# A change to a kernel

A Trainium2 kernel in raw Bass. Each change is traced through the code before it is run; then its result is given, and at the end why.

## The inputs

The reference program's inputs, by name, type and shape:

~~~text
x: float32 [1250, 768]
src: int32 [41250]
dst: int32 [41250]
edge_type_34: int32 [41250]
L0_gnn_norm_g: float32 [768]
L0_gnn_norm_b: float32 [768]
L0_gnn_W1: float32 [768, 768]
L0_gnn_a_src1: float32 [4, 192]
L0_gnn_a_dst1: float32 [4, 192]
L0_gnn_b1: float32 [768]
L0_gnn_W2: float32 [768, 192]
L0_gnn_a_src2: float32 [2, 96]
L0_gnn_a_dst2: float32 [2, 96]
L0_gnn_b2: float32 [192]
L0_gnn_Wu: float32 [960, 768]
L0_gnn_bu: float32 [768]
L1_gnn_W_rel: float32 [34, 768, 768]
L1_gnn_W_root: float32 [768, 768]
L1_gnn_b_rgcn: float32 [768]
L1_gnn_W_gcn: float32 [768, 768]
L1_gnn_b_gcn: float32 [768]
~~~

## The kernel

This version passes the check below. Parts that the changes do not touch are left out, as marked.

~~~python
from contextlib import ExitStack
import concourse.bass as bass
from concourse import mybir
ALU = mybir.AluOpType
ACT = mybir.ActivationFunctionType
AX = mybir.AxisListType
F32, F32R, F16, BF16, I32 = (mybir.dt.float32, mybir.dt.float32r, mybir.dt.float16,
                             mybir.dt.bfloat16, mybir.dt.int32)
ABSMAX = bass.bass_isa.ReduceOp.absmax
P = 128
def cdiv(a, b):
    return -(-a // b)
def program(nc, x, src, dst, etype, norm_g, norm_b, W1, a_src1, a_dst1, b1, W2, a_src2, a_dst2, b2,
            Wu, bu, W_rel, W_root, b_rgcn, W_gcn, b_gcn, out):
    N, D = x.shape
    E = src.shape[0]
    R = W_rel.shape[0]
    H1, C1 = a_src1.shape
    H2, C2 = a_src2.shape
    D2 = H2 * C2
    NT = cdiv(N, P)
    KT = D // P
    LAST = N - (NT - 1) * P
# ... lines 24 to 26 left out
    def rows(n):
        return LAST if n == NT - 1 else P
    EP = max(p for p in range(1, P + 1) if E % p == 0)
    EC = E // EP
    UT = 4
    UE = UT * P
    UNITS = (E + NT * UE) // UE
    ET = UNITS * UT
    CW = N + R
    BANK = 512
    CBANKS = [(a, min(a + BANK, CW)) for a in range(0, CW, BANK)]
    NBANKS = [(a, min(a + BANK, N)) for a in range(0, N, BANK)]
    HALVES = 2
    CH = D // HALVES
    ctx = ExitStack()
    with ctx:
        def sb(name, shape, dt):
            return ctx.enter_context(nc.sbuf_tensor(name, shape, dt))
        def sem(name):
            return ctx.enter_context(nc.semaphore(name))
        bank = [ctx.enter_context(nc.psum_tensor(f"bank{i}", [P, BANK], F32)) for i in range(8)]
        A0 = 0
        B0 = A0 + NT * CW * 4
        H0 = B0 + NT * N * 4
        M0 = H0 + NT * H1 * (C1 + 1) * 4
        V0 = M0 + NT * N * 2
        VSIZE = 22656
        arena = sb("arena", [P, (V0 + VSIZE) // 4], F32)
        def view(at, shape, dt=F32, parts=P):
            n = 1
            for s in shape:
                n *= s
            size = n * (2 if dt in (F16, BF16) else 4)
            assert at % 4 == 0 and size % 4 == 0 and at + size <= V0 + VSIZE, (at, size)
            v = arena[0:parts, at // 4:(at + size) // 4]
            if dt != F32:
                v = v.bitcast(dt)
            if len(shape) == 2:
                v = v.rearrange("p (a b) -> p a b", a=shape[0])
            elif len(shape) == 3:
                v = v.rearrange("p (a b c) -> p a b c", a=shape[0], b=shape[1])
            return v
        ident = sb("ident", [P, P], F32)
        ones = sb("ones", [P, P], F32)
        tri = sb("tri", [P, P], F32)
        iota = sb("iota", [P, N], F16)
        zeros = sb("zeros", [P, P], F16)
        src_s = sb("src_s", [P, ET], F32)
        dst_s = sb("dst_s", [P, ET], F32)
        typ_s = sb("typ_s", [P, ET], F32)
# ... lines 77 to 87 left out
        W2a = sb("W2a", [P, KT, 2 * H2], F32)
# ... lines 89 to 91 left out
        zz = sb("zz", [P, NT, H1], F32)
        lmax = sb("lmax", [P, NT, H1], F32)
# ... lines 94 to 103 left out
        small = sb("small", [P, 8 * NT], F32)
        credit = sb("credit", [P, 8], F32)
# ... lines 106 to 117 left out
        x1_dram = nc.dram_tensor("x1_dram", (N, D), F32, kind="Internal").ap()
        ia = [A0]
        def ix(shape, dt=F32):
# ... lines 121 to 123 left out
            v = view(ia[0], shape, dt, EP)
            ia[0] += n * 4
            return v
        src_i, dst_i, typ_i, tmp_i = (ix([EC], I32) for _ in range(4))
        src_f, typ_f, dloc_f, dbk_f, lane_f, tile_f, pos_f = (ix([EC]) for _ in range(7))
# ... lines 129 to 135 stand in the diff
        TILE = 5000
        wkA = A0 + NT * D * 4
        ring = [view(wkA + TILE * i, [N]) for i in range(4)]
        assert wkA + 4 * TILE <= B0
        h2 = view(A0, [NT, H2, C2 + 1])
        out2 = view(A0 + NT * H2 * (C2 + 1) * 4, [NT, D2])
        xnT = view(B0, [KT, N])
        cT = view(B0, [NT, N])
        xs = view(H0, [NT, D])
        h1a = view(H0, [NT, H1, C1 + 1])
        o1T = view(H0, [KT, N])
        W1s = view(M0, [KT, D])
# ... lines 148 to 156 stand in the diff
        W2s = view(V0, [KT, D2])
        bc1 = view(V0 + 4608, [N])
        bcL = view(V0 + 4608 + TILE, [N])
        diag = view(V0 + 4608 + 2 * TILE, [NT, P])
        iota_i = view(V0, [N], I32)
        prod2 = ring[0][:, 0:D2]
        a2s = view(V0 + 19728, [D2])
# ... lines 164 to 170 stand in the diff
        Wuo = view(M0 + KT * D * 4, [H2, D], F32, C2)
        XH = view(H0, [KT, N], F16)
        XL = view(H0 + KT * N * 2, [KT, N], F16)
        WB = KT * CH * 4
        w_raw = [view(A0 + i * WB, [KT, CH]) for i in range(2)]
        w_hi = [view(A0 + 2 * WB + i * WB, [KT, CH], F16) for i in range(2)]
# ... lines 177 to 188 left out
        idx_loaded, x_loaded, w1_loaded, w2_loaded, vec_loaded = (sem(n) for n in (
# ... lines 190 to 196 left out
        w1a_ready = sem("w1a_ready")
        xnT_psum, xnT_ready = sem("xnT_psum"), sem("xnT_ready")
# ... lines 199 to 205 stand in the diff
        cnt_psum, cnt_copied = sem("cnt_psum"), sem("cnt_copied")
        counts_ready, mask_ready, h_ones = sem("counts_ready"), sem("mask_ready"), sem("h_ones")
        rel_inv_ready, rel_inv_stored = sem("rel_inv_ready"), sem("rel_inv_stored")
        deg_ready, deg_sqrt = sem("deg_ready"), sem("deg_sqrt")
        cT_psum, cT_ready = sem("cT_psum"), sem("cT_ready")
        row_loaded = sem("row_loaded")
        a2_loaded, w2a_ready = sem("a2_loaded"), sem("w2a_ready")
        class Gat:
            def __init__(g, name, H, C, s, h, res, brow):
# ... lines 215 to 217 left out
                g.max, g.lk, g.t, g.ex = sem(f"{name}_max"), sem(f"{name}_lk"), sem(f"{name}_t"), sem(f"{name}_ex")
                g.p, g.pv, g.out = sem(f"{name}_p"), sem(f"{name}_pv"), sem(f"{name}_out")
            def acc(g, b, r, lo=0, hi=None):
                at = (b % g.per) * (g.C + 1)
                return bank[b // g.per][0:r, at + lo:at + (g.C + 1 if hi is None else hi)]
        gat1 = Gat("gat1", H1, C1, s1, h1a, out1, row_a)
        gat2 = Gat("gat2", H2, C2, s2, h2, out2, b2row)
        o1T_psum, o1T_ready = sem("o1T_psum"), sem("o1T_ready")
# ... lines 226 to 232 stand in the diff
        x1_stored = [sem("x1_stored0"), sem("x1_stored1")]
        w_loaded = [sem("w_loaded0"), sem("w_loaded1")]
# ... lines 235 to 243 left out
        wg_loaded, hT_psum, hT_ready, xw_psum, xw_ready = (sem(n) for n in (
            "wg_loaded", "hT_psum", "hT_ready", "xw_psum", "xw_ready"))
# ... lines 246 to 251 stand in the diff
        SUMS = 5
        YB = 4
        PER = cdiv(UNITS, 2 * (PAIRS - 2))
        AGG_PAIRS = UNITS // (2 * PER)
# ... lines 256 to 271 left out
        class Count:
            def __init__(self, s):
                self.s, self.n = s, 0
            def add(self, ins, k=1):
# ... lines 276 to 280 left out
        def _(sp):
            for t, v in ((dst, dst_i), (src, src_i), (etype, typ_i)):
                sp.dma_start(v, t.rearrange("(p c) -> p c", p=EP)).then_inc(idx_loaded, 16)
            full = (NT - 1) * P
            sp.dma_start(xs[:, 0:NT - 1, :], x[0:full, :].rearrange("(n p) d -> p n d", p=P)).then_inc(x_loaded, 16)
            sp.dma_start(xs[0:LAST, NT - 1, :], x[full:N, :]).then_inc(x_loaded, 16)
            sp.dma_start(W1s, W1.rearrange("(k p) o -> p k o", p=P)).then_inc(w1_loaded, 16)
            sp.dma_start(row_a[:, :], b1.partition_broadcast(P)).then_inc(row_loaded, 16)
            sp.wait_ge(counts_ready, 1)
            sp.dma_start(W2s, W2.rearrange("(k p) o -> p k o", p=P)).then_inc(w2_loaded, 16)
            for t, v in ((a_src2, a2s), (a_dst2, a2d)):
                sp.dma_start(v, t.rearrange("h c -> (h c)").partition_broadcast(P)).then_inc(a2_loaded, 16)
            sp.dma_start(b2row, b2.partition_broadcast(P)).then_inc(a2_loaded, 16)
# ... lines 294 to 296 left out
            sp.wait_ge(gat1.out, H1)
            sp.dma_start(row_a[:, :], bu.partition_broadcast(P)).then_inc(row_loaded, 16)
            sp.wait_ge(gat2.max, NT * H2)
            sp.dma_start(Wux, Wu[0:D, :].rearrange("(k p) o -> p k o", p=P)).then_inc(wu_loaded, 16)
            sp.dma_start(Wuo, Wu[D:D + D2, :].rearrange("(k p) o -> p k o", p=C2)).then_inc(wu_loaded, 16)
# ... lines 302 to 315 stand in the diff
            for i in range(YB):
                sp.dma_start(credit_dram[i:i + 1, :], ones[0:1, 0:16]).then_inc(y_stored[i], 16)
            W_rel_v = W_rel.rearrange("r (k p) o -> p r k o", p=P)
            W_root_v = W_root.rearrange("(k p) o -> p k o", p=P)
            def load(q, i, j):
                o = slice(q * CH, (q + 1) * CH)
# ... lines 322 to 348 left out
            for n in range(NT):
# ... lines 350 to 352 left out
                sp.dma_start(x1t[n % 2][0:r, :], x1_dram[n * P:n * P + r, :]).then_inc(x1_loaded[n % 2], 16)
# ... lines 354 to 357 left out
            sp.dma_start(out[(NT - 1) * P:N, :], ot[(NT - 1) % 2][0:LAST, :]).then_inc(out_stored[(NT - 1) % 2], 16)
# ... lines 359 to 361 left out
        def _(pool):
            n = Count(pool_seq)
            nc.gpsimd.iota(iota_i, pattern=[[1, N]], base=0, channel_multiplier=0).then_inc(iota_ready, 1)
            nc.gpsimd.memset(ones[:, :], 1.0).then_inc(const_ready, 1)
            nc.gpsimd.memset(zeros[:, :], 0.0).then_inc(const_ready, 1)
# ... lines 367 to 376 left out
            pool.wait_ge(xnT_psum, len(NBANKS) * KT)
            nc.gpsimd.memset(h1a[:, :, :, C1:C1 + 1], 1.0).then_inc(h_ones, 1)
            pool.wait_ge(o1T_psum, len(NBANKS) * KT)
            nc.gpsimd.memset(h2[:, :, :, C2:C2 + 1], 1.0).then_inc(h_ones, 1)
# ... lines 381 to 387 left out
            def weigh(u):
                nc.gpsimd.tensor_copy(idx_now[:, 0, :], idx_w[:, bass.ds(u * UT, UT)]).then_inc(idx_copied, 1)
                pool.wait_ge(idx_copied, u + 1)
                pool.nop(nofuse=True)
                for t in range(UT):
                    nc.gpsimd.indirect_dma_start(
                        out=w_now[:, t:t + 1], out_offset=None, in_=w_dram,
                        in_offset=bass.IndirectOffsetOnAxis(ap=idx_now[:, 0, t:t + 1], axis=0)).then_inc(w_loaded_now[t], 16)
                for t in range(UT):
                    pool.wait_ge(w_loaded_now[t], (u + 1) * 16)
                nc.gpsimd.tensor_copy(w_s[:, bass.ds(u * UT, UT)], w_now[:, :]).then_inc(edge_w, 1)
                pool.wait_ge(edge_w, u + 1)
            def gather(q, i, m, c):
                V, place, _ = unit(q, i, m, c)
                pool.wait_ge(e_hi, V * UT + UT)
                nc.gpsimd.tensor_copy(idx_now[:, place, :], idx_y[:, bass.ds((i * m + c) * UT, UT)]).then_inc(idx_copied, 1)
                pool.wait_ge(idx_copied, V + 1 + UNITS)
# ... lines 405 to 411 left out
            def stored(q):
                for i in range(YB):
                    pool.wait_ge(y_stored[i], 16 * ((q + 1) * R * NT // YB + 1))
# ... lines 415 to 441 left out
        def _(act):
# ... lines 443 to 453 left out
            for g in range(len(NBANKS)):
                a, b = NBANKS[g]
                for k in range(KT):
                    act.wait_ge(xnT_psum, g * KT + k + 1)
                    nc.scalar.activation(xnT[:, k, a:b], bank[(g * KT + k) % 6][:, 0:b - a], ACT.Identity,
                                         bias=bcol[:, k:k + 1], scale=gcol[:, k:k + 1]).then_inc(xnT_ready, 1)
            act.wait_ge(s1_psum, 1)
            act.wait_ge(const_ready, 7)
            w = 2 * H1
# ... lines 463 to 475 stand in the diff
            nc.scalar.copy(typ_s[:, :], bank[2][:, 0:ET]).then_inc(sorted_ready, 1)
            act.wait_ge(units_ready, 1)
            nc.scalar.copy(credit[:, 0:1], ones[:, 0:1]).then_inc(cnt_copied, len(CBANKS))
            with act.Fori(0, UNITS) as u:
                b = act.value_load(unit_bucket[0:1, bass.ds(u, 1)], min_val=0, max_val=NT - 1)
# ... lines 481 to 484 left out
            for c in range(NT):
                for g, (a, b) in enumerate(NBANKS):
                    i = c * len(NBANKS) + g
                    act.wait_ge(cT_psum, i + 1)
                    nc.scalar.copy(cT[0:rows(c), c, a:b], bank[i % 6][0:rows(c), 0:b - a]).then_inc(cT_ready, 1)
            act.wait_ge(deg_ready, 1)
            nc.scalar.activation(dsq[:, :], deg[:, :], ACT.Sqrt).then_inc(deg_sqrt, 1)
            def gat(g):
                def row(i, dst):
                    act.wait_ge(g.bc_psum, i + 1)
                    for j, (a, b) in enumerate(NBANKS):
                        ins = nc.scalar.copy(dst[:, a:b], bank[5 + j][:, 0:b - a])
                    ins.then_inc(g.bc, 1)
                for h in range(g.H):
                    if h:
                        act.wait_ge(g.max, NT * h)
                    row(h, bc1)
                def leaky(i):
# ... lines 503 to 544 stand in the diff
                    i = j * len(NBANKS) + g
                    act.wait_ge(o2T_psum, i + 1)
                    nc.scalar.copy(o2T[:, j, a:b], bank[i][0:C2, 0:b - a]).then_inc(o2T_ready, 1)
            def x1_high(n):
                r = rows(n)
                act.wait_ge(x1T_psum, n + 1)
                for j in range(2):
                    k0, k1 = (0, 4) if j == 0 else (4, KT)
                    ins = nc.scalar.activation(XH[:, k0:k1, n * P:n * P + r],
# ... lines 554 to 560 stand in the diff
                    act.wait_ge(y_psum, n - 1)
                for j in range(2):
                    k0, k1 = (0, 4) if j == 0 else (4, KT)
# ... lines 564 to 569 stand in the diff
                    x1_high(n - 1)
            x1_high(NT - 1)
            def high(q, i, j):
                c = wslot(q, j)
                act.wait_ge(w_scaled, step(q, i, j) + 1)
                nc.scalar.activation(w_hi[c], w_raw[c], ACT.Copy, scale=wscale[:, c:c + 1]).then_inc(w_hi_ready, 1)
            def edge_high(q, i, m, c):
                V, place, uses = unit(q, i, m, c)
                for t in range(UT):
                    act.wait_ge(g_loaded[place * UT + t], (uses + 1) * 16)
                    act.wait_ge(e_sum, V * UT + t + 1)
                    nc.scalar.activation(agg_hi[:, t, :], graw[place * UT + t], ACT.Copy,
                                         scale=w_s[:, bass.ds((i * m + c) * UT + t, 1)]).then_inc(e_hi, 1)
            def copy_out(q, i, j, n):
# ... lines 584 to 591 left out
                nc.scalar.activation(to, bank[n % RB][0:r, 0:CH], ACT.Copy, scale=winv[0:r, c:c + 1]).then_inc(r_copied, 1)
# ... lines 593 to 597 left out
            nc.scalar.copy(credit[:, 1:2], ones[:, 0:1]).then_inc(e_hi, 2 * UT)
# ... lines 599 to 601 left out
            for q in range(HALVES):
                one_step(q, 0, -1, False)
                high(q, 0, 1)
                if q:
                    act.wait_ge(edge_w, UNITS)
# ... lines 607 to 621 left out
            def xw_out(n):
                r = rows(n)
                for q in range(HALVES):
                    act.wait_ge(xw_psum, HALVES * n + q + 1)
                    nc.scalar.activation(hs[0:r, n, q * CH:(q + 1) * CH], bank[2 + 2 * (n % 2) + q][0:r, 0:CH], ACT.Copy,
                                         scale=dinv[0:r, n:n + 1]).then_inc(xw_ready, 1)
            for n in range(NT):
                r = rows(n)
                act.wait_ge(hT_psum, n + 1)
                if n >= 2:
                    act.wait_ge(xw_psum, HALVES * (n - 1))
# ... lines 633 to 644 left out
        def _(dve):
            seq = Count(dve_seq)
            def after(ins):
                dve.wait_ge(dve_seq, seq.add(ins))
# ... lines 649 to 659 left out
            for n in range(NT):
                r = rows(n)
                nc.vector.tensor_scalar(xs[0:r, n, :], xs[0:r, n, :], mv[0:r, n, 0:1], rstd[0:r, n:n + 1],
                                        ALU.subtract, ALU.mult).then_inc(xn_ready, 1)
# ... lines 664 to 684 left out
            nc.vector.tensor_copy(tot, scan[:, :, EC - 1]).then_inc(part_tot, 1)
            dve.wait_ge(part_psum, 1)
# ... lines 687 to 694 left out
            for k in range(NT):
                after(nc.vector.scalar_tensor_tensor(scan[:, k, :], scan[:, k, :], base[0:EP, k:k + 1], ohb[:, k, :],
                                                     ALU.add, ALU.mult))
                if k:
                    after(nc.vector.tensor_tensor(scan[:, 0, :], scan[:, 0, :], scan[:, k, :], ALU.add))
            after(nc.vector.tensor_copy(dst_i, scan[:, 0, :]))
            after(nc.vector.tensor_scalar(tmp_i, dst_i, P - 1, None, ALU.bitwise_and))
# ... lines 702 to 728 stand in the diff
            after(nc.vector.scalar_tensor_tensor(bt_f, bt_f, float(P), dst_s[:, :], ALU.mult, ALU.add))
            after(nc.vector.scalar_tensor_tensor(bt_f, bt_f, float(R), typ_s[:, :], ALU.mult, ALU.add))
            after(nc.vector.tensor_scalar(idx_w[:, :], bt_f, 0.0, None, ALU.max))
            with dve.Fori(0, UNITS // 2) as i:
# ... lines 733 to 743 stand in the diff
            for b in range(NT - 1, 0, -1):
                after(nc.vector.tensor_tensor(counts[:, b, :], counts[:, b, :], counts[:, b - 1, :], ALU.subtract))
# ... lines 746 to 755 left out
            dve.wait_ge(h_ready, NT * HALVES)
            for b in range(NT):
                nc.vector.tensor_scalar(mask[:, b, :], counts[:, b, 0:N], 0.0, -BIG, ALU.is_equal,
                                        ALU.mult).then_inc(mask_ready, 1)
            dve.wait_ge(deg_ready, 1)
            def rsqrt(r, sq, v):
                after(nc.vector.reciprocal(r, sq))
                after(nc.vector.tensor_tensor(v, v, r, ALU.mult))
                after(nc.vector.tensor_tensor(v, v, r, ALU.mult))
                after(nc.vector.tensor_scalar(v, v, -0.5, 1.5, ALU.mult, ALU.add))
# ... lines 766 to 780 stand in the diff
                def spread(colv):
                    if nd[0]:
                        dve.wait_ge(g.bc_psum, nd[0])
                    nd[0] += 1
                    nc.vector.tensor_tensor(diag, ident[:, :].unsqueeze(1).broadcast_to([P, NT, P]),
                                            colv.unsqueeze(2).broadcast_to([P, NT, P]), ALU.mult).then_inc(g.diag, 1)
# ... lines 787 to 797 left out
                dve.wait_ge(g.max, NT * g.H)
# ... lines 799 to 801 left out
                g_src, g_dst = g.s[:, :, 0:g.H], g.s[:, :, g.H:2 * g.H]
                after(nc.vector.tensor_tensor(z, g_dst, l, ALU.subtract))
                after(nc.vector.scalar_tensor_tensor(l, g_dst, SLOPE, l, ALU.mult, ALU.subtract))
                after(nc.vector.tensor_scalar(mx[:, :, 0:g.H], g_src, SLOPE, None, ALU.mult))
                def minus(i):
# ... lines 807 to 814 stand in the diff
                                                   ring[i % 4][0:r, :], ALU.add, ALU.max).then_inc(g.t, 1)
                def normalise(h):
                    dve.wait_ge(g.pv, NT * (h + 1))
                    for b in range(NT):
                        r = rows(b)
                        ins = nc.vector.reciprocal(rden[0:r, b:b + 1], g.acc(b, r, g.C))
                    after(ins)
                    for b in range(NT):
                        r = rows(b)
                        at = slice(h * g.C, (h + 1) * g.C)
                        ins = nc.vector.scalar_tensor_tensor(g.res[0:r, b, at], g.acc(b, r, 0, g.C), rden[0:r, b:b + 1],
# ... lines 826 to 831 stand in the diff
                    r = rows(c)
                    if (i + 1) % NT:
                        minus(i + 1)
                    dve.wait_ge(g.ex, i + 1)
# ... lines 836 to 848 stand in the diff
                r = rows(n)
                dve.wait_ge(x1_hi, n + 1)
# ... lines 851 to 857 left out
            def layernorm(y, r, n, sem_var, sem_std, done_):
# ... lines 859 to 862 left out
                nc.vector.tensor_scalar(rstd[0:r, c], mv[0:r, n, 1:2], EPS, None, ALU.add).then_inc(sem_var, 1)
                dve.wait_ge(sem_std, n + 1)
                rsqrt(small[0:r, c], sd[0:r, c], rstd[0:r, c])
                nc.vector.tensor_scalar(y[0:r, :], y[0:r, :], mv[0:r, n, 0:1], small[0:r, c],
                                        ALU.subtract, ALU.mult).then_inc(done_, 1)
# ... lines 868 to 881 stand in the diff
                if n:
                    x1_low(n - 1)
            x1_low(NT - 1)
            def prepare(q, i, j):
# ... lines 886 to 903 left out
                nc.vector.scalar_tensor_tensor(w_lo[c], w_raw[c], wscale[:, c:c + 1], w_hi[c],
                                               ALU.mult, ALU.subtract).then_inc(w_lo_ready, 1)
            def edge_low(q, i, m, c):
                V, place, _ = unit(q, i, m, c)
                for t in range(UT):
                    at = bass.ds((i * m + c) * UT + t, 1)
# ... lines 910 to 912 left out
                    nc.vector.scalar_tensor_tensor(agg_lo[:, t, :], graw[place * UT + t], w_s[:, at],
                                                   agg_hi[:, t, :].bitcast(F32), ALU.mult, ALU.subtract).then_inc(e_lo, 1)
            def edge_add(q, i, m, c):
# ... lines 916 to 920 left out
                nc.vector.tensor_tensor(hs_flat[:, o], hs_flat[:, o], bank[SUMS + place][:, 0:CH], ALU.add).then_inc(e_added, 1)
            nc.vector.memset(credit[:, 4:5], 0.0).then_inc(e_lo, 2 * UT)
            nc.vector.memset(credit[:, 5:6], 0.0).then_inc(e_added, 2)
# ... lines 924 to 970 left out
        def _(pe):
            pe.wait_ge(const_ready, 7)
            for g, (a, b) in enumerate(NBANKS):
                pe.wait_ge(xn_ready, cdiv(b, P))
                for k in range(KT):
# ... lines 976 to 978 left out
                    for n in range(a // P, cdiv(b, P)):
                        r = rows(n)
                        ins = nc.tensor.transpose(bank[i % 6][:, n * P - a:n * P - a + r], xs[0:r, n, k * P:(k + 1) * P],
# ... lines 982 to 987 stand in the diff
                r = rows(n)
                for k in range(KT):
# ... lines 990 to 1023 stand in the diff
            ins.then_inc(cnt_psum, len(CBANKS) + 1)
            with pe.Fori(0, UNITS // 2) as i:
                for jj in range(2):
                    u = i * 2 + jj
                    for j, (lo, hi) in enumerate(CBANKS):
# ... lines 1029 to 1037 left out
            pe.wait_ge(cnt_copied, (UNITS + 1) * len(CBANKS))
            for c in range(NT):
                for g, (a, b) in enumerate(NBANKS):
# ... lines 1041 to 1047 left out
                    ins.then_inc(cT_psum, 1)
            pe.wait_ge(cT_ready, NT * len(NBANKS))
            def gat(g, ones_wait):
                nb = [0]
                def row():
                    pe.wait_ge(g.diag, nb[0] + 1)
                    if nb[0]:
                        pe.wait_ge(g.bc, nb[0])
                    nb[0] += 1
                    flat = diag.rearrange("p n q -> p (n q)")
                    for j, (a, b) in enumerate(NBANKS):
                        ins = nc.tensor.matmul(bank[5 + j][:, 0:b - a], ones[:, :], flat[:, a:b], start=True, stop=True)
                    ins.then_inc(g.bc_psum, 1)
# ... lines 1061 to 1069 stand in the diff
                            pe.wait_ge(g.out, h)
                        rc = rows(c)
                        for b in range(NT):
                            r = rows(b)
                            ins = nc.tensor.matmul(g.acc(b, r), ring[(h * NT + c) % 4][0:rc, b * P:b * P + r],
# ... lines 1075 to 1080 stand in the diff
                for k in range(KT):
                    i = g * KT + k
                    if i >= 6:
                        pe.wait_ge(o1T_ready, i - 5)
                    for n in range(a // P, cdiv(b, P)):
                        r = rows(n)
                        ins = nc.tensor.transpose(bank[i % 6][:, n * P - a:n * P - a + r], out1[0:r, n, k * P:(k + 1) * P],
# ... lines 1088 to 1101 stand in the diff
                    pe.wait_ge(h2_ready, n - 3)
                for k in range(KT):
# ... lines 1104 to 1109 stand in the diff
            pe.wait_ge(gat2.out, H2)
            pe.wait_ge(gat2.bc, 3 * H2)
            for j in range(H2):
                for g, (a, b) in enumerate(NBANKS):
                    i = j * len(NBANKS) + g
# ... lines 1115 to 1119 left out
            pe.wait_ge(o2T_ready, H2 * len(NBANKS))
            def x1_turn(n):
                r = rows(n)
                pe.wait_ge(x1_ready, n + 1)
                if n:
                    pe.wait_ge(x1_lo, n)
                for k in range(KT):
# ... lines 1127 to 1143 stand in the diff
                    o = slice(q * CH, (q + 1) * CH)
                    acc = bank[2 + 2 * (n % 2) + q][0:r, 0:CH]
                    for k in range(KT):
                        nc.tensor.matmul(acc, xT[n % 2][:, k, 0:r], Wux[:, k, o], start=(k == 0), stop=False)
                    for j in range(H2):
# ... lines 1149 to 1194 left out
            pe.wait_ge(e_added, HALVES * UNITS + 2)
            pe.wait_ge(r_copied, STEPS * NT)
            pe.wait_ge(wg_loaded, 16)
            def xw(n):
                r = rows(n)
                pe.wait_ge(hT_ready, n + 1)
                if n >= 2:
                    pe.wait_ge(xw_ready, HALVES * (n - 1))
# ... lines 1203 to 1218 left out
            pe.wait_ge(xw_ready, HALVES * NT)
# ... lines 1220 to 1251 left out
~~~

## The check

Each version is built for the chip and then run in the instruction-level simulator with its race detector on. The run must end, and the outputs must be finite and agree with the reference within bounds. A version can fail by a data race, a semaphore race, a deadlock, NaN or inf, wrong values, a read of memory that it has not written, or a refusal by the build. The simulator fills memory that was never written with NaN and refuses most reads of bytes that still belong to an earlier tile.

## Change 1, to the kernel above

~~~diff
--- before.py
+++ after.py
@@ -129,7 +129,9 @@
         ohb = ix([NT, EC])
         scan = ix([NT, EC])
         ones_e = ix([EC])
-        assert ia[0] <= B0
+        oh_t = ohb[:, :, :].rearrange("p b c -> p (b c)").bitcast(F16)
+        bu_f, bt_f = (view(ia[0] + 4 * k, [n]) for k, n in ((0, UNITS), (UNITS, ET)))
+        assert ia[0] + 4 * (UNITS + ET) <= B0
         counts = view(A0, [NT, CW])
         countsf = view(A0, [NT * CW])
         out1 = view(A0, [NT, D])
@@ -148,9 +150,10 @@
         a1s = view(M0 + KT * D * 4, [D])
         a1d = view(M0 + KT * D * 4 + D * 4, [D])
         mask = view(M0, [NT, N], BF16)
-        NL = 5
-        oh_l = view(V0, [NL, 3, P], F16)
-        oh_t = view(V0 + NL * 3 * P * 2, [NL, ET], F16)
+        NL = 15
+        oh_l = view(V0, [NL, 4, P], F16)
+        oh_t = oh_t[:, 0:NL * ET].rearrange("p (s t) -> p s t", s=NL)
+        assert EC % NL == 0 and NL * 4 * P * 2 <= 18432
         oh_s = view(V0, [2 * UT, CW], F16)
         oh_d = view(V0 + 2 * UT * CW * 2, [2 * UT, P], F16)
         prod = view(V0 + 18432, [D])
@@ -164,7 +167,8 @@
         a2d = view(V0 + 19728 + 4 * D2, [D2])
         b2row = view(V0 + 19728 + 8 * D2, [D2])
         o2T = view(A0 + NT * H2 * (C2 + 1) * 4 + NT * D2 * 4, [H2, N], F32, C2)
-        xt = [view(wkA + i * D * 4, [D]) for i in range(2)]
+        xt = [view(at, [D]) for at in (wkA, wkA + D * 4, V0, V0 + D * 4)]
+        XB = len(xt)
         xT = [view(wkA + (2 + i) * D * 4, [KT, P]) for i in range(2)]
         yt = [view(wkA + (4 + i) * D * 4, [D]) for i in range(2)]
         Wux = view(M0, [KT, D])
@@ -199,7 +203,7 @@
         s1_psum, s1_ready = sem("s1_psum"), sem("s1_ready")
         h_psum, h_ready = sem("h_psum"), sem("h_ready")
         part_tot, part_psum = sem("part_tot"), sem("part_psum")
-        oh_ready, oh_free = sem("oh_ready"), sem("oh_free")
+        oh_lane, oh_ready, oh_fields, oh_free = (sem(n) for n in ("oh_lane", "oh_ready", "oh_fields", "oh_free"))
         sort_psum, sorted_ready = sem("sort_psum"), sem("sorted_ready")
         units_ready = sem("units_ready")
         cnt_oh = sem("cnt_oh")
@@ -226,7 +230,7 @@
         h2_psum, h2_ready, s2_psum, s2_ready = sem("h2_psum"), sem("h2_ready"), sem("s2_psum"), sem("s2_ready")
         o2T_psum, o2T_ready = sem("o2T_psum"), sem("o2T_ready")
         wu_loaded = sem("wu_loaded")
-        xt_loaded = [sem("xt_loaded0"), sem("xt_loaded1")]
+        xt_loaded = [sem(f"xt_loaded{i}") for i in range(XB)]
         xT_psum, xT_ready, y_psum, y_var, y_std, x1_ready = (sem(n) for n in (
             "xT_psum", "xT_ready", "y_psum", "y_var", "y_std", "x1_ready"))
         x1T_psum, x1_hi, x1_lo = (sem(n) for n in ("x1T_psum", "x1_hi", "x1_lo"))
@@ -246,6 +250,14 @@
         x1_loaded = [sem("x1_loaded0"), sem("x1_loaded1")]
         gcn_psum, o_var, o_std, o_ready = sem("gcn_psum"), sem("o_var"), sem("o_std"), sem("o_ready")
         out_stored = [sem("out_stored0"), sem("out_stored1")]
+        SORT_PARTS = 11
+        SORT_STEPS = EC // NL // SORT_PARTS
+        H_BANK, HB = 3, 3
+        H_FIRST = 8
+        assert SORT_PARTS * SORT_STEPS * NL == EC
+        def h_with(m):
+            left = NT * HALVES - H_FIRST
+            return range(H_FIRST + left * m // SORT_PARTS, H_FIRST + left * (m + 1) // SORT_PARTS)
         PAIRS = R // 2
         STEPS = HALVES * (R + 1)
         RB = 5
@@ -302,14 +314,14 @@
             sp.wait_ge(gat2.out, H2)
             for n in range(NT):
                 r = rows(n)
-                if n >= 2:
-                    sp.wait_ge(x1_ready, n - 1)
-                sp.dma_start(xt[n % 2][0:r, :], x[n * P:n * P + r, :]).then_inc(xt_loaded[n % 2], 16)
-                if n >= 1:
-                    sp.wait_ge(x1_ready, n)
-                    sp.dma_start(x1_dram[(n - 1) * P:n * P, :], yt[(n - 1) % 2][:, :]).then_inc(x1_stored[(n - 1) % 2], 16)
-            sp.wait_ge(x1_ready, NT)
-            sp.dma_start(x1_dram[(NT - 1) * P:N, :], yt[(NT - 1) % 2][0:LAST, :]).then_inc(x1_stored[(NT - 1) % 2], 16)
+                m = n - XB
+                if m >= 0:
+                    sp.wait_ge(x1_ready, m + 1)
+                    sp.dma_start(x1_dram[m * P:(m + 1) * P, :], yt[m % 2][:, :]).then_inc(x1_stored[m % 2], 16)
+                sp.dma_start(xt[n % XB][0:r, :], x[n * P:n * P + r, :]).then_inc(xt_loaded[n % XB], 16)
+            for m in range(NT - XB, NT):
+                sp.wait_ge(x1_ready, m + 1)
+                sp.dma_start(x1_dram[m * P:m * P + rows(m), :], yt[m % 2][0:rows(m), :]).then_inc(x1_stored[m % 2], 16)
             for i in range(2):
                 sp.wait_ge(x1_stored[i], 16 * len(range(i, NT, 2)))
             sp.dma_start(row_a[:, :], b_gcn.partition_broadcast(P)).then_inc(row_loaded, 16)
@@ -463,13 +475,25 @@
             nc.scalar.copy(s1[:, 0:NT - 1, :], bank[7][:, 0:w * (NT - 1)].rearrange("p (n h) -> p n h", h=w))
             nc.scalar.copy(s1[0:LAST, NT - 1, :], bank[7][0:LAST, w * (NT - 1):w * NT]).then_inc(s1_ready, 1)
             hh = H1 // HALVES
-            for n in range(NT):
-                r = rows(n)
-                for q in range(HALVES):
-                    i = n * HALVES + q
-                    act.wait_ge(h_psum, i + 1)
-                    nc.scalar.copy(h1a[0:r, n, q * hh:(q + 1) * hh, 0:C1],
-                                   bank[i % 4][0:r, 0:CH].rearrange("p (h c) -> p h c", h=hh)).then_inc(h_ready, 1)
+            def h_copy(i):
+                n, q = divmod(i, HALVES)
+                r = rows(n)
+                act.wait_ge(h_psum, i + 1)
+                nc.scalar.copy(h1a[0:r, n, q * hh:(q + 1) * hh, 0:C1],
+                               bank[H_BANK + i % HB][0:r, 0:CH].rearrange("p (h c) -> p h c", h=hh)).then_inc(h_ready, 1)
+            for i in range(H_FIRST):
+                h_copy(i)
+            for m in range(SORT_PARTS):
+                with act.Fori(m * SORT_STEPS, (m + 1) * SORT_STEPS) as i:
+                    for k in range(NL):
+                        c = i * NL + k
+                        at = bass.ds(c, 1)
+                        act.wait_ge(oh_lane, c + 1)
+                        nc.scalar.activation(oh_l[0:EP, k, 2, :], oh_l[0:EP, k, 0, :], ACT.Copy, scale=dloc_f[:, at])
+                        nc.scalar.activation(oh_l[0:EP, k, 3, :], oh_l[0:EP, k, 0, :], ACT.Copy,
+                                             scale=typ_f[:, at]).then_inc(oh_fields, 1)
+                for i in h_with(m):
+                    h_copy(i)
             act.wait_ge(sort_psum, 1)
             nc.scalar.copy(src_s[:, :], bank[0][:, 0:ET]).then_inc(sorted_ready, 1)
             nc.scalar.activation(dst_s[:, :], bank[1][:, 0:ET], ACT.Copy, bias=-1.0).then_inc(sorted_ready, 1)
@@ -503,42 +527,44 @@
                     h, c = divmod(i, NT)
                     r = rows(c)
                     if c == 0:
-                        if h == 0:
-                            act.wait_ge(g.max, NT * g.H)
-                        else:
-                            act.wait_ge(g.t, NT * h)
-                            act.wait_ge(g.lk, NT * h)
-                        row(g.H + 2 * h, bc1)
-                        row(g.H + 2 * h + 1, bcL)
                         act.wait_ge(g.bc, g.H + 2 * h + 1)
                     if i >= 4:
                         act.wait_ge(g.pv, i - 3)
                     nc.scalar.activation(ring[i % 4][0:r, :], bc1[0:r, :], ACT.Identity,
                                          bias=mx[0:r, c, h:h + 1]).then_inc(g.lk, 1)
+                act.wait_ge(g.max, NT * g.H)
+                row(g.H, bc1)
+                row(g.H + 1, bcL)
                 leaky(0)
                 for i in range(g.H * NT):
-                    if (i + 1) % NT:
+                    h, c = divmod(i, NT)
+                    if c + 1 < NT:
                         leaky(i + 1)
-                    r = rows(i % NT)
+                    r = rows(c)
                     act.wait_ge(g.t, i + 1)
                     nc.scalar.activation(ring[i % 4][0:r, :], ring[i % 4][0:r, :], ACT.Exp).then_inc(g.ex, 1)
-                    if (i + 1) % NT == 0 and i + 1 < g.H * NT:
+                    if h + 1 < g.H and c == NT - 2:
+                        act.wait_ge(g.lk, NT * (h + 1))
+                        row(g.H + 2 * h + 2, bc1)
+                    if h + 1 < g.H and c == NT - 1:
                         leaky(i + 1)
+                        act.wait_ge(g.t, NT * (h + 1))
+                        row(g.H + 2 * h + 3, bcL)
             gat(gat1)
             for g, (a, b) in enumerate(NBANKS):
                 for k in range(KT):
                     i = g * KT + k
                     act.wait_ge(o1T_psum, i + 1)
                     nc.scalar.copy(o1T[:, k, a:b], bank[i % 6][:, 0:b - a]).then_inc(o1T_ready, 1)
+            for n in range(NT):
+                r = rows(n)
+                act.wait_ge(h2_psum, n + 1)
+                nc.scalar.copy(h2[0:r, n, :, 0:C2],
+                               bank[n % 4][0:r, 0:D2].rearrange("p (h c) -> p h c", h=H2)).then_inc(h2_ready, 1)
             act.wait_ge(s2_psum, 1)
             w = 2 * H2
             nc.scalar.copy(s2[:, 0:NT - 1, :], bank[7][:, 0:w * (NT - 1)].rearrange("p (n h) -> p n h", h=w))
             nc.scalar.copy(s2[0:LAST, NT - 1, :], bank[7][0:LAST, w * (NT - 1):w * NT]).then_inc(s2_ready, 1)
-            for n in range(NT):
-                r = rows(n)
-                act.wait_ge(h2_psum, n + 1)
-                nc.scalar.copy(h2[0:r, n, :, 0:C2],
-                               bank[n % 4][0:r, 0:D2].rearrange("p (h c) -> p h c", h=H2)).then_inc(h2_ready, 1)
             gat(gat2)
             for j in range(H2):
                 for g, (a, b) in enumerate(NBANKS):
@@ -554,7 +580,7 @@
                                                bank[6 + j][:, 0:(k1 - k0) * P].rearrange("p (k n) -> p k n", n=P)[:, :, 0:r],
                                                ACT.Copy, scale=XSCALE)
                 ins.then_inc(x1_hi, 1)
-            for n in range(NT):
+            def x_copy(n):
                 r = rows(n)
                 act.wait_ge(xT_psum, n + 1)
                 if n >= 2:
@@ -564,6 +590,11 @@
                     ins = nc.scalar.copy(xT[n % 2][:, k0:k1, 0:r],
                                          bank[j][:, 0:(k1 - k0) * P].rearrange("p (k n) -> p k n", n=P)[:, :, 0:r])
                 ins.then_inc(xT_ready, 1)
+            x_copy(0)
+            for n in range(NT):
+                r = rows(n)
+                if n + 1 < NT:
+                    x_copy(n + 1)
                 act.wait_ge(y_var, n + 1)
                 nc.scalar.activation(sd[0:r, n:n + 1], rstd[0:r, n:n + 1], ACT.Sqrt).then_inc(y_std, 1)
                 if n:
@@ -702,27 +733,22 @@
             after(nc.vector.tensor_copy(lane_f, tmp_i))
             after(nc.vector.tensor_scalar(tmp_i, dst_i, 7, None, ALU.arith_shift_right))
             after(nc.vector.tensor_copy(tile_f, tmp_i))
-            bu_f = view(V0 + 16384, [UNITS])
-            bt_f = view(V0 + 16384 + 4 * UNITS, [ET])
             after(nc.vector.tensor_scalar(bu_f, iota[:, 0:UNITS], uend[:, 0:1], None, ALU.is_ge))
             for k in range(1, NT - 1):
                 after(nc.vector.scalar_tensor_tensor(bu_f, iota[:, 0:UNITS], uend[:, k:k + 1], bu_f, ALU.is_ge, ALU.add))
             after(nc.vector.tensor_copy(bt_f.rearrange("p (u t) -> p u t", t=UT),
                                         bu_f.unsqueeze(2).broadcast_to([P, UNITS, UT])))
             nc.vector.tensor_copy(unit_bucket[:, :], bu_f).then_inc(units_ready, 1)
-            with dve.Fori(0, EC // (2 * NL)) as i:
-                for j in range(2 * NL):
-                    c = i * (2 * NL) + j
-                    s = j % NL
+            with dve.Fori(0, EC // NL) as i:
+                for k in range(NL):
+                    c = i * NL + k
                     at = bass.ds(c, 1)
                     dve.wait_ge(oh_free, c + 1)
-                    nc.vector.tensor_scalar(oh_l[0:EP, s, 0, :], iota[0:EP, 0:P], lane_f[:, at], src_f[:, at],
+                    nc.vector.tensor_scalar(oh_l[0:EP, k, 0, :], iota[0:EP, 0:P], lane_f[:, at], None,
+                                            ALU.is_equal).then_inc(oh_lane, 1)
+                    nc.vector.tensor_scalar(oh_l[0:EP, k, 1, :], iota[0:EP, 0:P], lane_f[:, at], src_f[:, at],
                                             ALU.is_equal, ALU.mult)
-                    nc.vector.tensor_scalar(oh_l[0:EP, s, 1, :], iota[0:EP, 0:P], lane_f[:, at], dloc_f[:, at],
-                                            ALU.is_equal, ALU.mult)
-                    nc.vector.tensor_scalar(oh_l[0:EP, s, 2, :], iota[0:EP, 0:P], lane_f[:, at], typ_f[:, at],
-                                            ALU.is_equal, ALU.mult)
-                    nc.vector.tensor_scalar(oh_t[0:EP, s, :], iota[0:EP, 0:ET], tile_f[:, at], None,
+                    nc.vector.tensor_scalar(oh_t[0:EP, k, :], iota[0:EP, 0:ET], tile_f[:, at], None,
                                             ALU.is_equal).then_inc(oh_ready, 1)
             dve.wait_ge(sorted_ready, 3)
             nc.vector.scalar_tensor_tensor(idx_y[:, :], typ_s[:, :], float(N), src_s[:, :], ALU.mult, ALU.add)
@@ -733,11 +759,14 @@
                 for j in range(2):
                     u = i * 2 + j
                     dve.wait_ge(cnt_psum, u * len(CBANKS) + 1)
+                    nc.vector.tensor_tensor(oh_s[:, j * UT:(j + 1) * UT, N:CW],
+                                            iota[:, 0:R].unsqueeze(1).broadcast_to([P, UT, R]),
+                                            typ_s[:, bass.ds(u * UT, UT)].unsqueeze(2).broadcast_to([P, UT, R]),
+                                            ALU.is_equal)
                     for t in range(UT):
                         at = bass.ds(u * UT + t, 1)
                         s = j * UT + t
                         nc.vector.tensor_scalar(oh_d[:, s, :], iota[:, 0:P], dst_s[:, at], None, ALU.is_equal)
-                        nc.vector.tensor_scalar(oh_s[:, s, N:CW], iota[:, 0:R], typ_s[:, at], None, ALU.is_equal)
                         nc.vector.tensor_scalar(oh_s[:, s, 0:N], iota[:, 0:N], src_s[:, at], None,
                                                 ALU.is_equal).then_inc(cnt_oh, 1)
             dve.wait_ge(cnt_copied, (UNITS + 1) * len(CBANKS))
@@ -766,15 +795,6 @@
                 after(nc.vector.tensor_tensor(r, r, v, ALU.mult))
             dve.wait_ge(deg_sqrt, 1)
             rsqrt(dinv[:, :], dsq[:, :], deg[:, :])
-            dve.wait_ge(w2_loaded, 16)
-            dve.wait_ge(a2_loaded, 48)
-            dve.wait_ge(cT_psum, NT * len(NBANKS))
-            for k in range(KT):
-                for j, a in enumerate((a2s, a2d)):
-                    after(nc.vector.tensor_tensor(prod2, W2s[:, k, :], a, ALU.mult))
-                    after(nc.vector.tensor_reduce(W2a[:, k, j * H2:(j + 1) * H2],
-                                                  prod2.rearrange("p (h c) -> p h c", h=H2), AX.X, ALU.add))
-            nc.vector.memset(credit[:, 2:3], 0.0).then_inc(w2a_ready, 1)
             def gat(g, s_ready):
                 dve.wait_ge(s_ready, 1)
                 nd = [0]
@@ -807,8 +827,6 @@
                     h, c = divmod(i, NT)
                     r = rows(c)
                     if c == 0:
-                        spread(lmax[:, :, h])
-                        spread(zz[:, :, h])
                         dve.wait_ge(g.bc, g.H + 2 * h + 2)
                     dve.wait_ge(g.lk, i + 1)
                     nc.vector.scalar_tensor_tensor(ring[i % 4][0:r, :], bcL[0:r, :], g.s[0:r, c, h:h + 1],
@@ -826,6 +844,8 @@
                                                              g.brow[0:r, at], ALU.mult, ALU.add)
                     ins.then_inc(g.out, 1)
                     dve.wait_ge(g.out, h + 1)
+                spread(lmax[:, :, 0])
+                spread(zz[:, :, 0])
                 minus(0)
                 for i in range(g.H * NT):
                     h, c = divmod(i, NT)
@@ -836,13 +856,25 @@
                     dve.wait_ge(cT_ready, NT * len(NBANKS)) if i == 0 else None
                     nc.vector.scalar_tensor_tensor(ring[i % 4][0:r, :], ring[i % 4][0:r, :], 1.0, cT[0:r, c, :],
                                                    ALU.min, ALU.mult).then_inc(g.p, 1)
+                    if c >= NT - 2 and h + 1 < g.H:
+                        spread(lmax[:, :, h + 1] if c == NT - 2 else zz[:, :, h + 1])
                     if c == NT - 1:
-                        normalise(h)
                         if h + 1 < g.H:
                             minus(i + 1)
+                        normalise(h)
             dve.wait_ge(mask_ready, NT)
             dve.wait_ge(row_loaded, 16)
+            dve.wait_ge(cT_psum, NT * len(NBANKS))
             gat(gat1, s1_ready)
+            dve.wait_ge(w2_loaded, 16)
+            dve.wait_ge(a2_loaded, 48)
+            dve.wait_ge(gat1.pv, NT * H1)
+            for k in range(KT):
+                for j, a in enumerate((a2s, a2d)):
+                    after(nc.vector.tensor_tensor(prod2, W2s[:, k, :], a, ALU.mult))
+                    after(nc.vector.tensor_reduce(W2a[:, k, j * H2:(j + 1) * H2],
+                                                  prod2.rearrange("p (h c) -> p h c", h=H2), AX.X, ALU.add))
+            nc.vector.memset(credit[:, 2:3], 0.0).then_inc(w2a_ready, 1)
             gat(gat2, s2_ready)
             dve.wait_ge(row_loaded, 32)
             def x1_low(n):
@@ -868,14 +900,14 @@
             for n in range(NT):
                 r = rows(n)
                 y = yt[n % 2]
-                dve.wait_ge(xt_loaded[n % 2], 16 * (n // 2 + 1))
+                dve.wait_ge(xt_loaded[n % XB], 16 * (n // XB + 1))
                 dve.wait_ge(y_psum, n + 1)
                 if n >= 2:
                     dve.wait_ge(x1_stored[n % 2], 16 * (n // 2))
                     dve.wait_ge(x1T_psum, n - 1)
                 for q in range(HALVES):
                     o = slice(q * CH, (q + 1) * CH)
-                    ins = nc.vector.tensor_tensor(y[0:r, o], bank[2 + 2 * (n % 2) + q][0:r, 0:CH], xt[n % 2][0:r, o], ALU.add)
+                    ins = nc.vector.tensor_tensor(y[0:r, o], bank[2 + 2 * (n % 2) + q][0:r, 0:CH], xt[n % XB][0:r, o], ALU.add)
                 after(ins)
                 after(nc.vector.tensor_tensor(y[0:r, :], y[0:r, :], row_a[0:r, :], ALU.add))
                 layernorm(y, r, n, y_var, y_std, x1_ready)
@@ -982,6 +1014,10 @@
                                                   ident[0:r, 0:r])
                     ins.then_inc(xnT_psum, 1)
             pe.wait_ge(xnT_ready, len(NBANKS) * KT)
+            pe.wait_ge(part_tot, 1)
+            nc.tensor.matmul(bank[6][0:EP, 0:NT], tri[0:EP, 0:EP], small[0:EP, 0:NT], start=True, stop=True)
+            nc.tensor.matmul(bank[6][:, NT:2 * NT], ones[0:EP, :], small[0:EP, 0:NT], start=True,
+                             stop=True).then_inc(part_psum, 1)
             pe.wait_ge(w1a_ready, 1)
             w = 2 * H1
             for n in range(NT):
@@ -990,34 +1026,34 @@
                     ins = nc.tensor.matmul(bank[7][0:r, w * n:w * n + w], xnT[:, k, n * P:n * P + r], W1a[:, k, :],
                                            start=(k == 0), stop=(k == KT - 1))
             ins.then_inc(s1_psum, 1)
-            for n in range(NT):
-                r = rows(n)
-                for q in range(HALVES):
-                    i = n * HALVES + q
-                    if i >= 4:
-                        pe.wait_ge(h_ready, i - 3)
-                    for k in range(KT):
-                        ins = nc.tensor.matmul(bank[i % 4][0:r, 0:CH], xnT[:, k, n * P:n * P + r],
-                                               W1s[:, k, q * CH:(q + 1) * CH], start=(k == 0), stop=(k == KT - 1))
-                    ins.then_inc(h_psum, 1)
-            pe.wait_ge(h_ready, NT * HALVES)
-            pe.wait_ge(part_tot, 1)
-            nc.tensor.matmul(bank[6][0:EP, 0:NT], tri[0:EP, 0:EP], small[0:EP, 0:NT], start=True, stop=True)
-            nc.tensor.matmul(bank[6][:, NT:2 * NT], ones[0:EP, :], small[0:EP, 0:NT], start=True,
-                             stop=True).then_inc(part_psum, 1)
+            def h_product(i):
+                n, q = divmod(i, HALVES)
+                r = rows(n)
+                if i >= HB:
+                    pe.wait_ge(h_ready, i - HB + 1)
+                for k in range(KT):
+                    ins = nc.tensor.matmul(bank[H_BANK + i % HB][0:r, 0:CH], xnT[:, k, n * P:n * P + r],
+                                           W1s[:, k, q * CH:(q + 1) * CH], start=(k == 0), stop=(k == KT - 1))
+                ins.then_inc(h_psum, 1)
+            for i in range(H_FIRST):
+                h_product(i)
             for f in range(3):
                 ins = nc.tensor.matmul(bank[f][:, 0:ET], zeros[:, :], iota[:, 0:ET], start=True, stop=True)
             ins.then_inc(oh_free, NL)
-            with pe.Fori(0, EC // (2 * NL)) as i:
-                for j in range(2 * NL):
-                    c = i * (2 * NL) + j
-                    s = j % NL
-                    pe.wait_ge(oh_ready, c + 1)
-                    for f in range(3):
-                        ins = nc.tensor.matmul(bank[f][:, 0:ET], oh_l[0:EP, s, f, :], oh_t[0:EP, s, :],
-                                               start=False, stop=False, skip_group_check=True)
-                    ins.then_inc(oh_free, 1)
-            nc.tensor.matmul(bank[3][:, 0:8], zeros[:, :], iota[:, 0:8], start=True, stop=True).then_inc(sort_psum, 1)
+            for m in range(SORT_PARTS):
+                with pe.Fori(m * SORT_STEPS, (m + 1) * SORT_STEPS) as i:
+                    for k in range(NL):
+                        c = i * NL + k
+                        pe.wait_ge(oh_ready, c + 1)
+                        pe.wait_ge(oh_fields, c + 1)
+                        for f in range(3):
+                            ins = nc.tensor.matmul(bank[f][:, 0:ET], oh_l[0:EP, k, 1 + f, :], oh_t[0:EP, k, :],
+                                                   start=False, stop=False, skip_group_check=True)
+                        ins.then_inc(oh_free, 1)
+                for i in h_with(m):
+                    h_product(i)
+            nc.tensor.matmul(bank[6][:, 0:8], zeros[:, :], iota[:, 0:8], start=True, stop=True).then_inc(sort_psum, 1)
+            pe.wait_ge(h_ready, NT * HALVES)
             pe.wait_ge(sorted_ready, 3)
             for j, (lo, hi) in enumerate(CBANKS):
                 ins = nc.tensor.matmul(bank[j][:, 0:hi - lo], zeros[:, :], iota[:, 0:hi - lo], start=True, stop=True)
@@ -1061,9 +1097,9 @@
                 for h in range(g.H):
                     row()
                 pe.wait_ge(h_ones, ones_wait)
+                row()
+                row()
                 for h in range(g.H):
-                    row()
-                    row()
                     for c in range(NT):
                         pe.wait_ge(g.p, h * NT + c + 1)
                         if c == 0 and h:
@@ -1075,6 +1111,8 @@
                                                    g.h[0:rc, c, h, :], start=(c == 0 and b % g.per == 0),
                                                    stop=(c == NT - 1), skip_group_check=True)
                         ins.then_inc(g.pv, 1)
+                        if c >= NT - 2 and h + 1 < g.H:
+                            row()
             gat(gat1, 1)
             pe.wait_ge(gat1.out, H1)
             for g, (a, b) in enumerate(NBANKS):
@@ -1088,14 +1126,6 @@
                                                   ident[0:r, 0:r])
                     ins.then_inc(o1T_psum, 1)
             pe.wait_ge(o1T_ready, len(NBANKS) * KT)
-            pe.wait_ge(w2a_ready, 1)
-            w = 2 * H2
-            for n in range(NT):
-                r = rows(n)
-                for k in range(KT):
-                    ins = nc.tensor.matmul(bank[7][0:r, w * n:w * n + w], o1T[:, k, n * P:n * P + r], W2a[:, k, :],
-                                           start=(k == 0), stop=(k == KT - 1))
-            ins.then_inc(s2_psum, 1)
             for n in range(NT):
                 r = rows(n)
                 if n >= 4:
@@ -1104,6 +1134,14 @@
                     ins = nc.tensor.matmul(bank[n % 4][0:r, 0:D2], o1T[:, k, n * P:n * P + r], W2s[:, k, :],
                                            start=(k == 0), stop=(k == KT - 1))
                 ins.then_inc(h2_psum, 1)
+            pe.wait_ge(w2a_ready, 1)
+            w = 2 * H2
+            for n in range(NT):
+                r = rows(n)
+                for k in range(KT):
+                    ins = nc.tensor.matmul(bank[7][0:r, w * n:w * n + w], o1T[:, k, n * P:n * P + r], W2a[:, k, :],
+                                           start=(k == 0), stop=(k == KT - 1))
+            ins.then_inc(s2_psum, 1)
             pe.wait_ge(h2_ready, NT)
             pe.wait_ge(s2_ready, 1)
             gat(gat2, 2)
@@ -1127,17 +1165,20 @@
                     ins = nc.tensor.transpose(bank[6 + k // 4][:, (k % 4) * P:(k % 4) * P + r],
                                               yt[n % 2][0:r, k * P:(k + 1) * P], ident[0:r, 0:r])
                 ins.then_inc(x1T_psum, 1)
-            pe.wait_ge(wu_loaded, 32)
-            for n in range(NT):
-                r = rows(n)
-                pe.wait_ge(xt_loaded[n % 2], 16 * (n // 2 + 1))
-                if n:
-                    pe.wait_ge(xT_ready, n)
+            def x_turn(n):
+                r = rows(n)
+                pe.wait_ge(xt_loaded[n % XB], 16 * (n // XB + 1))
                 for k in range(KT):
                     ins = nc.tensor.transpose(bank[k // 4][:, (k % 4) * P:(k % 4) * P + r],
-                                              xt[n % 2][0:r, k * P:(k + 1) * P], ident[0:r, 0:r])
+                                              xt[n % XB][0:r, k * P:(k + 1) * P], ident[0:r, 0:r])
                 ins.then_inc(xT_psum, 1)
+            pe.wait_ge(wu_loaded, 32)
+            x_turn(0)
+            for n in range(NT):
+                r = rows(n)
                 pe.wait_ge(xT_ready, n + 1)
+                if n + 1 < NT:
+                    x_turn(n + 1)
                 if n >= 2:
                     pe.wait_ge(x1_ready, n - 1)
                 for q in range(HALVES):
~~~

### Trace

1. Hunks in the diff's order.
- Views: `oh_t` moves into `ohb`'s bytes as F16; `bu_f`, `bt_f` move behind `ones_e`; `NL` 5 to 15; `oh_l` gains a fourth field; `xt` gets four slots, two of them at V0.
- Semaphores: new `oh_lane`, `oh_fields`; `xt_loaded` becomes four. `SORT_PARTS`, `h_with`, `H_BANK`, `HB` are new.
- SP: x loads run four ahead of the x1 stores.
- ACT: `h_copy` on banks 3-5 interleaved with the sort; ACT makes fields 2 and 3; `row` copies in `gat` move earlier; h2 copies go before s2; `x_copy` runs one ahead.
- DVE: sort loop writes fields 0, 1 and `oh_t`; one `tensor_tensor` makes the type one-hots; spreads move; the W2a block moves after `gat(gat1, ...)`.
- PE: `part_psum` earlier; sort split; rows early; h2 products before the `w2a_ready` wait; `x_turn` one ahead.

2. Sizes. `TILE = 5000` as [N] F32 gives N=1250, NT=10, LAST=98. The 5120-byte `diag` ends at 19728, matching `a2s`. `W2s` in 4608 bytes with KT=6 fits D2=192. The new `oh_l` is 15·4·128·2 = 15360 bytes, below the asserted 18432 and below `prod`. EC must be a multiple of 165, and the old loop stepped 10, so 330 fits both. With EC=330, `ohb` holds 6600 F16 elements and `oh_t` needs 15·ET. For E near 42000, ET is about 368, or 5520. The 32 index columns take 42240 bytes plus about 1840, under 50000. No refusal follows from what is printed.

3. Does the three-engine sort ring race or stall? PE gives `oh_free` 15. For c=0 DVE passes at 1, writes field 0 and increments `oh_lane`; ACT waits `c + 1`, reads field 0 and writes 2 and 3, then `oh_fields`; PE waits `oh_ready` and `oh_fields`, reads `1 + f`, then increments `oh_free`. At c=15 DVE needs 16, which means PE finished c=0 and, through `oh_fields`, ACT finished reading slot 0. At c=329 it needs 330 of 345. Fields 1, 2, 3 are src, dst, type, matching the three copies. `dloc_f` and `typ_f` precede `oh_lane` on DVE. This closes.

4. Can h work block it? `h_with` gives 8..8 for m=0 and 18..19 for m=10, 12 in all. PE and ACT both place them after part m. `h_product(8)` waits `h_ready` 6, already given by the first eight copies; 19 waits 17, whose last copy, `h_copy(16)`, comes after part 8. Banks 3-5 are disjoint from sort banks 0-2, and `xnT_ready` freed all six. Bank 6 holds `part_psum` output, then the eight-column fence; DVE read it before any `oh_ready`, which PE waits on. `pe.wait_ge(h_ready, NT * HALVES)` stands before the counts.

5. `oh_t` in `ohb`: the last use of `ohb` is an `after(...)` in the k loop, so DVE has finished it. `bt_f` in the A region is read for `idx_w` before the first `cnt_oh`; the counts copies are partly left out but follow products made from `cnt_oh`. The batched `oh_s[..., N:CW]` write sits under the same `cnt_psum` wait as its slots and before the unit's `cnt_oh` increments. Its two inputs start on partition 0, both in SBUF.

6. Early rows in `gat`. At c=8 DVE spreads `lmax` of the next head after `g.p`; PE makes the row after its `pv`; ACT waits `g.lk` 10(h+1) before overwriting `bc1`, so `leaky` of c=9 is done. At c=9 ACT issues the next `leaky(i + 1)`, whose bc wait H+2h+3 is met by that row. ACT then waits `g.t` before overwriting `bcL`. PE's second row waits for bc of the first, and `spread` waits `g.bc_psum` before touching `diag`. `minus(i + 1)` comes before `normalise`, but PE's next head needs `g.p`, which follows. No cycle.

7. The x stage. SP loads n=0..3; at n=4 it waits `x1_ready` 1, stores m=0 and refills slot 0. DVE at n=2 waits `x1_stored[0]` 16, which that store gives; at n=9 it waits 64 on slot 1, met by m=7 in the tail. V0 slots overlay `W2s` and `bc1`; SP waits `gat2.out`, which lies beyond their last readers. `x_turn(n + 1)` follows `xT_ready` n+1; `x_copy(n + 1)` waits `y_psum` n. Closed.

8. The moved W2a block takes `dve.wait_ge(w2_loaded, 16)` with it. The retained `cT_psum` wait still guards the ring bytes for gat1, and `gat1.pv` guards `prod2`. Who else depended on that block? PE used to execute `pe.wait_ge(w2a_ready, 1)` before both products; DVE's `w2a_ready` carried the knowledge that `W2s` had landed.

9. Now PE runs, after `o1T_ready`, `nc.tensor.matmul(bank[n % 4][0:r, 0:D2], o1T[...], W2s[:, k, :], ...)` and only afterwards `w2a_ready`. For n=0 the `if n >= 4` wait does not even apply. Is the DMA known to be complete by another path? `gat1.out` reaches H1 inside DVE's `gat(gat1, ...)`, ahead of its `w2_loaded` wait. `o1T_ready` comes from ACT, which waits only on `o1T_psum` there. `gat1.pv`, `g.p`, `g.bc` and `cT_ready` precede the block too. `counts_ready` orders only the issue of the DMA, since SP does not wait for it.

10. Could a long delay or queue order serve? The Trainium skill's DMA page says that a DMA's data has landed only once its semaphore holds the full increment. SP issuing later transfers proves nothing, and PE waits on none of them here. The printed PE stretch from `o1T_ready` to the matmul has no `w2_loaded` wait. A hidden wait in PE's counting or cT lines, or in another engine's omitted lines upstream, cannot be excluded.

11. `W2s` would usually hold its data by then, since all of gat1 runs between, so the values may be right. Still, the DMA's write to V0..V0+4608 and PE's read of the same bytes have no ordering edge in the printed code. The later s2 product reads W2a under `w2a_ready` and is sound.

12. Weighing: sort ring, early rows, buffers and banks close. The single open access is PE's h2 read of `W2s`, unordered with its load on every schedule, as far as printed lines show. The forecast is a reported data race; a hidden wait on `w2_loaded` is the main way it would pass.

Verdict before the run: it fails with a data race (chance of passing: 25 in 100).

### Result

The version failed with a data race.

~~~text
RaceCondition: Single-core race (core 0)
READ(arena) without proper synchronization with prior op WRITE(arena) that updates w2_loaded to 16, but this READ only waited on w2_loaded >= 0. The prior op is SDMA packets on HWDGE queue of SP (qSPDynamicHW) engines 0,1,2,3,4,5,6,7,8,9,10,11,12,13,14,15 (#7 on engine 0).
Prior Instruction I-60 :  SP DMACopy wait:S[counts_ready]>=1 out=[dt.float32@arena_set+39310:[[44974, 128], [192, 6], [1, 192]]] in=[dt.float32@in_L0_gnn_W2_dram_set:[[192, 128], [24576, 6], [1, 192]]] queue=qSPDynamicHW mode=Copy oob_is_err=True cce_op=AluOpType.bypass single_packet=False ant_dge_precooked=True  update:S[w2_loaded]+=16
Current Instruction I-11444 :  PE Matmult wait:S[o1T_ready]>=18 out=[dt.float32@bank0_set:[[512, 128], [1, 192]]] in=[dt.float32@arena_set+39310:[[44974, 128], [1, 192]], dt.float32@arena_set+25340:[[44974, 128], [1, 128]]] start_tensor_calc=True stop_tensor_calc=False tile_size=(128, 128) tile_position=(0, 0) 
Prior Instruction Traceback:
  File 
~~~

## Trying a fix

Steps 8 to 11 found it: the reader is PE's first h2 `Matmult`, waiting only on `o1T_ready` 18; the unordered writer is SP's `W2s` load, `w2_loaded` 16. The traceback is cut. PE needs its own `w2_loaded` wait; keeping h2 before `w2a_ready` preserves the change's order.

~~~diff
--- before.py
+++ after.py
@@ -1127,4 +1127,5 @@
                     ins.then_inc(o1T_psum, 1)
             pe.wait_ge(o1T_ready, len(NBANKS) * KT)
+            pe.wait_ge(w2_loaded, 16)
             for n in range(NT):
                 r = rows(n)
~~~

The single load of `W2s` raises `w2_loaded` by exactly 16, so the new wait orders all six row blocks before any h2 product. SP issues that load after `counts_ready`, independently of h2, so no cycle arises, and no space is added. The main risk is a fault in gat2 or the x stage, which the stopped run had not reached; their printed waits and buffer reuse close, so a pass is likely. Chance of passing: 88 in 100.

The patched version passed the check.

The run confirms that PE's direct wait on `w2_loaded` clears the reported race and that no later check fails; the patched version was not run on a chip. The patch cures the fault: it orders the load before h2 and gives up only an h2 start ahead of that load. The h2 products still precede `pe.wait_ge(w2a_ready, 1)`. The try's "PE needs its own `w2_loaded` wait" is too strict: by the printed code, `dve.wait_ge(w2_loaded, 16)` placed before `gat(gat1, s1_ready)` would also order the load before h2, because PE waits on `gat1.out`; that was not run.

## Why change 1 failed

The message shows the missing wait, and the Trainium skill's DMA page gives the rule: data has landed only once the full increment has arrived. Before the change, PE's `pe.wait_ge(w2a_ready, 1)` stood ahead of both products, and DVE raised `w2a_ready` after its own wait for the load. A chip has the same missing order and could multiply stale bytes. All of gat1 lies between issue and read, so a bad result is probably rare; not run.

The trace in hindsight. Step 8 decided it by asking what `w2a_ready` had carried for PE, and step 9 followed the h2 read to the missing edge. The recount agrees: `h_product(8)` waits 8 − 3 + 1 = 6, the last `h_with` part is 18..19, and `x1_stored[1]` at n=9 needs 16 · 4 = 64, met by m=7. The 42240 bytes in step 2 rest on EC=330. Steps 10 and 12 left room for a hidden wait in omitted lines; the message's "w2_loaded >= 0" removes it. The patched version passes with one added line, so the sort ring, early rows and x slots of steps 3 to 7 passed the check together with it; none was tested alone.

To carry over. When a consumer is moved ahead of a semaphore wait, list every write, by a DMA or by another engine, that this wait vouched for indirectly, and check that each buffer the consumer reads still has that write's completion ordered before it; for a DMA that is its full increment.
